# Transformer block with graph attention, feed-forward, top-k similarity attention and routed experts

A Trainium2 kernel in raw Bass, and a series of changes to it. Each change is traced through the code, then its result is given.

The kernel places T = 8 row tiles of 128 tokens in SBUF and works on two halves of HT = 4 tiles. The tensor, scalar and vector engines each carry out their own part of the stages in `SCHEDULE`, and named semaphores such as `xn_ready`, `xnT_done` and `flag_ready` order the engines between stages. The tensor engine writes the eight banks of `PS`, the scalar engine copies or activates out of them, and the vector engine does normalisation, selection and residual sums in `xr`. A Python generator, `below`, emits the top-k threshold search in pieces, which `search` places between other vector stages according to `FILL`. Runtime flags send the graph attention and the search to slower general code when their fast forms do not hold, and the routed experts run last in a loop over pairs of blocks.

## The inputs

The reference program's inputs, by name, type and shape:

~~~text
x: float32 [4, 256, 256]
ctx_512: float32 [4, 256, 64]
g_xattn: float32 [2]
g_ffn: float32 [2]
L0_xattn_W0: float32 [8, 64, 32]
L0_xattn_a_self0: float32 [8, 32]
L0_xattn_a_neigh0: float32 [8, 32]
L0_xattn_b0: float32 [8, 32]
L0_xattn_W1: float32 [8, 256, 32]
L0_xattn_a_self1: float32 [8, 32]
L0_xattn_a_neigh1: float32 [8, 32]
L0_xattn_b1: float32 [8, 32]
L0_ffn_gate_w: float32 [704, 256]
L0_ffn_up_w: float32 [704, 256]
L0_ffn_down_w: float32 [256, 704]
L0_ffn_gate_s: float32 [704]
L0_ffn_up_s: float32 [704]
L0_ffn_down_s: float32 [256]
L1_xattn_Wq: float32 [64, 64]
L1_xattn_Wk: float32 [64, 64]
L1_xattn_gamma_raw: float32 []
L1_ffn_gate_w: float32 [8, 256]
L1_ffn_w1: float32 [8, 512, 256]
L1_ffn_w2: float32 [8, 256, 512]
L1_ffn_w3: float32 [8, 512, 256]
~~~

## The kernel

This version passes the check below. Parts that the changes do not touch are left out, as marked.

~~~python
from contextlib import ExitStack
import concourse.bass as bass
from concourse import mybir
F32, I32, U32, BF16 = mybir.dt.float32, mybir.dt.int32, mybir.dt.uint32, mybir.dt.bfloat16
ALU = mybir.AluOpType
ACT = mybir.ActivationFunctionType
AX = mybir.AxisListType
P = 128
B, N, C = 4, 256, 256
T = B * N // P
D = 64
H, FO = 8, 32
WX = H * FO + 2 * H
INTER = 704
IT = -(-INTER // P)
E, F = 8, 512
TOPK = max(1, int(N * 0.3))
ROUNDS = -(-TOPK // 8)
GUESS, AIM, SLOPES = 0.524, TOPK - 9, (100.0, 140.0)
HUGE = 2.0 ** 100
SLOTS = 2 * B * N
NB = SLOTS // P + E - 1
NL = NB + 2
PAIRS_MIN, PAIRS_MAX = SLOTS // P // 2, (NB - 1) // 2
PAD = 4096
HT = T // 2
HN = HT * P
EPS = 1e-5
BIG = 1e10
LEAD, ULPS, LOGIT = 2e4, 2.0 ** -21, 2000.0
def rows(ap):
    n = 1
    for s in ap.shape:
        n *= s
    flat = ap if len(ap.shape) == 1 else ap.rearrange("a b -> (a b)")
    return flat.rearrange("(a n) -> a n", a=1).to_broadcast([P, n])
def build(nc, x_in, ctx_in, ctxT_in, g_xattn, g_ffn, gamma, w0_in, w0T_in, b0_in, w1_in, w1T_in, a_in, b1_in,
          gw_in, uw_in, dw_in, gs_in, us_in, ds_in, wq_in, wk_in, rg_in, e1_in, e3_in, e2_in,
          out, force_general=False):
    xn3_dram = nc.dram_tensor("xn3_rows", [B * N, C], F32, kind="Internal").ap()
    ctx = ExitStack()
    with ctx:
        def sb(name, shape, dt=F32):
            return ctx.enter_context(nc.sbuf_tensor(name, shape, dt))
        def sem(name):
            return ctx.enter_context(nc.semaphore(name))
        PS = ctx.enter_context(nc.psum_tensor("PS", [P, 8, 512], F32))
# ... lines 48 to 141 left out
        O = sb("O", [P, 2, T, E])
# ... lines 143 to 167 left out
        RH = sb("RH", [P, 6, 2 * T, NL], BF16)
# ... lines 169 to 267 left out
        up1_done = sem("up1_done")
        up3_done = sem("up3_done")
        silu_tanh = sem("silu_tanh")
        w_ready = sem("w_ready")
        gated = sem("gated")
        hhT_done = sem("hhT_done")
        hhT_copied = sem("hhT_copied")
        y_done = sem("y_done")
        y_scaled = sem("y_scaled")
        sidx_set = sem("sidx_set")
        scattered = [sem(f"scattered{q}") for q in range(2)]
        CONSTS = 15
        BANK = (6, 4)
        WARM_UP, WARM_UP_FFN = 12, 10
        PARTS = ((0, HT), (HT, HT // 2), (HT + HT // 2, HT // 2))
        TURN_BANK = (6, 0, 2)
        SCHEDULE = ([("queries", 0), ("pick", 0), ("graph_hot", 0), ("pick", 1), ("graph_first", 0),
                     ("graph_hidden", 0), ("hidden_elu", 0), ("sims", 0), ("graph_hot", 1), ("spread", 0),
                     ("logits", 0),
                     ("scales", 0), ("graph_first", 1), ("count", 0), ("graph_feat", 0), ("move", 1),
                     ("graph_hidden", 1), ("hidden_elu", 1), ("count", 1), ("graph_out", 0),
                     ("graph_feat", 1), ("graph_elu", 0), ("move", 2), ("graph_out", 1),
                     ("sigmoids", 0),
                     ("graph_check", 0), ("norm_ffn", 0), ("turn_ffn", 0), ("graph_elu", 1), ("graph_check", 1)]
                    + [("ffn_up", 0, 0), ("ffn_up", 0, 1), ("norm_ffn", 1), ("ffn_up", 0, 2),
                       ("ffn_up", 0, 3), ("ffn_up", 0, 4), ("turn_ffn", 1), ("ffn_up", 0, 5), ("lost", 0),
                       ("keep", 0), ("keep", 1)]
                    + [("ffn_down", 0), ("kept", 0), ("attn_stats", 0), ("ffn_up", 1, 0), ("attn", 0),
                       ("moe_stats", 0), ("ffn_up", 1, 1), ("norm_moe", 0), ("ffn_up", 1, 2), ("turn_moe", 0),
                       ("ffn_up", 1, 3), ("router", 0), ("ffn_up", 1, 4), ("choices", 0), ("ffn_up", 1, 5),
                       ("kept", 1)]
                    + [("ffn_down", 1), ("attn_stats", 1), ("ffn_down", 2), ("attn_stats", 2), ("attn", 1),
                       ("moe_stats", 1), ("attn", 2), ("moe_stats", 2), ("norm_moe", 1), ("turn_moe", 1),
                       ("norm_moe", 2), ("turn_moe", 2), ("router", 1), ("router", 2), ("choices", 1),
                       ("choices", 2)])
        order = lambda names: {stage: n for n, stage in enumerate(s for s in SCHEDULE if s[0] in names)}
        LN = order(("pick", "norm_ffn", "attn_stats", "moe_stats"))
        XT = order(("turn_ffn", "turn_moe"))
        HEAD_STEPS = 12
        PRE_STEPS, MID_STEPS, POST_STEPS = 3, 7, 5
        BATCH_STEPS = PRE_STEPS + MID_STEPS + POST_STEPS + 2 * H * HEAD_STEPS
        def pairs_in_use(engine):
            engine.wait_ge(blocks_ready, 1)
            return engine.value_load(blocks[0:1, 1:2], min_val=PAIRS_MIN, max_val=PAIRS_MAX)
# ... lines 312 to 333 left out
            def load_expert(e):
                for w, src in ((e1, e1_in), (e3, e3_in), (e2, e2_in)):
                    sp.dma_start(w[:, e * 1024:(e + 1) * 1024], src[e]).then_inc(experts_loaded, 16)
# ... lines 337 to 355 left out
        def _(pool):
            done = [0]
            def own(ins):
                done[0] += 1
                ins.then_inc(pool_done, 1)
                pool.wait_ge(pool_done, done[0])
            pool.memset(ones[:, :], 1.0).then_inc(consts, 1)
            pool.memset(nhalf[:, :], -0.5).then_inc(consts, 1)
            pool.memset(one8[:, :], 1.0).then_inc(consts, 1)
# ... lines 365 to 392 left out
            def gather(j, q):
                pool.tensor_copy(gidx[q][:, :], idsu[:, bass.ds(j, 1)]).then_inc(gidx_set, 1)
                pool.wait_ge(gidx_set, j + 1)
                pool.sem_inc(pool_passed)
                pool.indirect_dma_start(
                    out=xg[q], out_offset=None, in_=xn3_dram,
                    in_offset=bass.IndirectOffsetOnAxis(ap=gidx[q][:, 0:1], axis=0),
                    bounds_check=bound, oob_is_err=False).then_inc(gathered[q], 16)
# ... lines 401 to 440 left out
        def _(act):
# ... lines 442 to 453 left out
            def queries(h):
                for q in range(2):
                    act.wait_ge(qk_done, q + 1)
                    act.activation(th[0:D, q, :], PS[0:D, q, :], copy).then_inc(qk_copied, 1)
                for q in range(2):
                    act.wait_ge(qk_done, q + 3)
                    act.activation(hT[0:D, q, :], PS[0:D, 2 + q, :], copy).then_inc(qk_copied, 1)
            def sims(h):
                for q in range(4):
                    act.wait_ge(sim_done, q + 1)
                    act.activation(sim[:, 2 * q:2 * q + 2, :], PS[:, q, :].rearrange("p (a n) -> p a n", a=2),
                                   copy, scale=1.0 / 16.0).then_inc(sim_copied, 1)
            def logits(h):
                act.wait_ge(wa_done, 1)
                act.activation(w0x[:, H * FO:WX], PS[0:D, 0, 0:2 * H], copy)
                act.activation(w1x[:, :, H * FO:WX], PS[:, 0, 2 * H:6 * H].rearrange("p (k n) -> p k n", k=2),
                               copy).then_inc(wa_copied, 1)
                act.wait_ge(st0_done, 1)
                act.activation(st0[:, :, :], PS[:, 1, 0:T * 2 * H].rearrange("p (t n) -> p t n", t=T),
                               copy).then_inc(st0_copied, 1)
            def count(n):
                act.wait_ge(guess_ready, n + 1)
                for t in range(T):
                    ins = act.activation(a2[:, t, :], sim[:, t, :], ACT.Sign, bias=bar[:, n, t:t + 1],
                                         accum_out=signs[:, t:t + 1])
                ins.then_inc(row_counted, 1)
            def sigmoids(h):
                act.wait_ge(row_counted, 2)
                act.activation(a2[:, :, :], sim[:, :, :], ACT.Tanh, scale=0.5).then_inc(act_done, 1)
                act.wait_ge(act_done, 1)
                act.activation(a2[:, :, :], a2[:, :, :], copy, bias=1.0).then_inc(sig_ready, 1)
            def graph_hot(h):
                for b in range(2):
                    act.wait_ge(hotT_done, 2 * h + b + 1)
                    act.activation(hotT[h][:, b, :, :], PS[:, BANK[h] + b, :].rearrange("p (m n) -> p m n", m=2),
                                   copy).then_inc(hotT_copied, 1)
            def graph_first(h):
                act.wait_ge(g0_done, h + 1)
                act.activation(g0T[h][:, :], PS[0:D, BANK[h], :], copy).then_inc(g0_copied, 1)
            def graph_hidden(h):
                act.wait_ge(gat_loaded, 16 * 4)
                act.wait_ge(h0_done, h + 1)
                for k in range(2):
                    ins = act.activation(z[h][:, k * HN:(k + 1) * HN], PS[:, BANK[h] + k, :], ACT.Exp, bias=b0[:, k:k + 1])
                ins.then_inc(h0_exp, 1)
            def graph_feat(h):
                for i in range(HT):
                    act.wait_ge(feat_done, HT * h + i + 1)
                    act.activation(feat[h][:, i, :], PS[:, BANK[h] + i % 2, 0:WX], copy).then_inc(feat_copied, 1)
            def graph_out(h):
                act.wait_ge(out1_done, h + 1)
                act.activation(z[h][:, :], PS[:, BANK[h]:BANK[h] + 2, :].rearrange("p b n -> p (b n)"), ACT.Exp).then_inc(out1_exp, 1)
            def general_path(h):
                sem_g = general[h]
                with act.Fori(0, 2) as b:
                    start = b * BATCH_STEPS + 1
                    for at in (PRE_STEPS, PRE_STEPS + H * HEAD_STEPS + MID_STEPS):
                        with act.Fori(0, H) as hd:
# ... lines 512 to 514 left out
                            act.activation(gEa[:, 1, :], gEb[:, 1, :], ACT.Exp, bias=gnm[:, 1:2],
                                           accum_out=gsum[:, 1:2]).then_inc(sem_g, 1)
                        act.wait_ge(sem_g, start + (at + H * HEAD_STEPS + 2))
                        act.activation(gEb[:, :, :], gEa[:, :, :], ACT.Exp).then_inc(sem_g, 1)
                act.wait_ge(sem_g, 1 + 2 * BATCH_STEPS)
            def graph_check(h):
                act.wait_ge(flag_ready, h + 1)
                r = act.value_load(flag[0:1, h:h + 1], min_val=0, max_val=1)
                with act.If(r):
                    general_path(h)
            def turn_ffn(h):
                act.wait_ge(xnT_done, XT["turn_ffn", h] + 1)
                act.activation(xnT[:, h, :, :], PS[:, 6:8, :], copy).then_inc(xnT_copied, 1)
            def turn_moe(p):
                t, n = PARTS[p]
                bank, at = TURN_BANK[p], (t % HT) * P
                act.wait_ge(xnT_done, XT["turn_moe", p] + 1)
                act.wait_ge(ffn_u_done, IT * (t // HT + 1))
                act.activation(xnT[:, t // HT, :, at:at + n * P], PS[:, bank:bank + 2, 0:n * P], copy)\
                   .then_inc(xnT_copied, 1)
            def ffn_up(h, it):
                n = h * IT + it
                M = min(P, INTER - it * P)
# ... lines 538 to 554 left out
            def copy_xgT(j, q):
                act.wait_ge(xgT_done, j + 1)
                act.activation(xgT[q], PS[:, 4, q * 256:(q + 1) * 256].rearrange("p (k n) -> p k n", k=2),
                               copy).then_inc(xgT_copied, 1)
            def silu(j, q):
                act.wait_ge(up1_done, j + 1)
                act.activation(th[:, q, :], PS[:, q, :], ACT.Tanh, scale=0.5).then_inc(silu_tanh, 1)
            def copy_hhT(j, q):
                act.wait_ge(hhT_done, j + 1)
                act.activation(hhT[q], PS[:, 5, :], copy).then_inc(hhT_copied, 1)
            def scale_y(j, q):
                act.wait_ge(y_done, j + 1)
                act.wait_ge(coef_ready, 1)
                act.activation(yv[q], PS[:, 6 + q, 0:C], copy,
                               scale=coef[:, bass.ds(j, 1)]).then_inc(y_scaled, 1)
# ... lines 570 to 572 left out
            def pair(i, first=False):
                for q in range(2):
# ... lines 575 to 584 left out
                    scale_y(j - 1, other)
            pair(0, first=True)
            pairs = pairs_in_use(act)
            with act.Fori(1, pairs) as i:
# ... lines 589 to 593 left out
        def _(dve):
            done = [0]
            def own(ins):
                done[0] += 1
                ins.then_inc(dve_done, 1)
                dve.wait_ge(dve_done, done[0])
            def mark(ins):
                done[0] += 1
                ins.then_inc(dve_done, 1)
                return done[0]
            def after(n):
                dve.wait_ge(dve_done, n)
            def stats(src, tiles=HT, at=0):
                for i in range(tiles):
                    ins = dve.bn_stats(stat[:, at + i, :], src[:, i, :])
                own(ins)
                for i in range(tiles):
                    ins = dve.bn_aggr(mv[:, at + i, :], stat[:, at + i, :])
                own(ins)
                dve.tensor_scalar(veps[:, at:at + tiles], mv[:, at:at + tiles, 1], EPS, None, ALU.add)\
                   .then_inc(var_ready, 1)
            def deviations(n):
                search(FILL.get(("deviation", n), 0))
                dve.wait_ge(rstd_ready, n + 1)
            FILL = {("move", 2): 1, ("deviation", LN["norm_ffn", 0]): 1, ("graph_check", 1): 6,
                    ("deviation", LN["norm_ffn", 1]): 2, ("ffn_up", 0, 0): 4, ("ffn_up", 0, 1): 2,
                    ("ffn_up", 0, 2): 1, ("ffn_up", 0, 3): 2, ("ffn_up", 0, 4): 3, ("ffn_up", 0, 5): 2}
            def half(t, h):
                return t[:, h * HT:(h + 1) * HT, :]
            def spread(h):
                dve.wait_ge(sim_copied, 4)
                for t in range(T):
                    ins = dve.bn_stats(row_stat[:, t, :], sim[:, t, :])
                own(ins)
                for t in range(T):
                    ins = dve.bn_aggr(row_mv[:, t, :], row_stat[:, t, :])
                ins.then_inc(row_var_ready, 1)
                dve.wait_ge(row_dev_ready, 1)
                own(dve.scalar_tensor_tensor(out=guess[:, :], in0=row_dev[:, :], scalar=-GUESS, in1=row_mv[:, :, 0],
                                             op0=ALU.mult, op1=ALU.subtract))
                dve.tensor_copy(bar[:, 0, :], guess[:, :]).then_inc(guess_ready, 1)
            def move(n):
                dve.wait_ge(row_counted, n)
                own(dve.tensor_scalar(step[:, :], signs[:, :], 0.5 / SLOPES[n - 1],
                                      (N / 2 - AIM) / SLOPES[n - 1], ALU.mult, ALU.add))
                own(dve.tensor_tensor(step[:, :], step[:, :], row_dev[:, :], ALU.mult))
                own(dve.tensor_tensor(guess[:, :], guess[:, :], step[:, :], ALU.subtract))
                dve.tensor_copy(bar[:, n, :], guess[:, :]).then_inc(guess_ready, 1)
            def below():
                own(dve.tensor_scalar(guess[:, :], guess[:, :], -1.0, None, ALU.mult))
                for t in range(0, T, 2):
                    pair = ((0, t), (1, t + 1))
                    for q, i in pair:
                        n = mark(dve.tensor_scalar(work[:, q, :], sim[:, i, :], guess[:, i:i + 1], 0.0, ALU.is_ge,
                                                   ALU.add, accum_out=above[:, i:i + 1]))
                    yield
                    after(n)
                    for q, i in pair:
                        n = mark(dve.scalar_tensor_tensor(out=work[:, q, :], in0=work[:, q, :], scalar=-HUGE,
                                                          in1=sim[:, i, :], op0=ALU.mult, op1=ALU.add))
                    yield
                    after(n)
                    for q, i in pair:
                        n = mark(dve.max(out=top16[:, i, 0:8], in_=work[:, q, :]))
                    yield
                    after(n)
                    for q, i in pair:
                        n = mark(dve.match_replace(out=work[:, q, :], in_to_replace=top16[:, i, 0:8],
                                                   in_values=work[:, q, :], imm_value=-HUGE))
                    yield
                    after(n)
                    for q, i in pair:
                        n = mark(dve.max(out=top16[:, i, 8:16], in_=work[:, q, :]))
                    yield
                    after(n)
                own(dve.tensor_scalar(above[:, :], above[:, :], -1.0, float(TOPK - 1), ALU.mult, ALU.add))
                own(dve.tensor_tensor(which[:, :, :], iota_16[:, :].unsqueeze(1).to_broadcast([P, T, 16]),
                                      above[:, :].unsqueeze(2).to_broadcast([P, T, 16]), ALU.is_equal))
                own(dve.tensor_reduce(found[:, 0, :], which[:, :, :], AX.X, ALU.add))
                own(dve.tensor_tensor(which[:, :, :], which[:, :, :], top16[:, :, :], ALU.mult))
                own(dve.tensor_reduce(bar[:, 3, :], which[:, :, :], AX.X, ALU.add))
                own(dve.tensor_reduce(found[:, 1, 0:1], found[:, 0, :], AX.X, ALU.min))
                dve.tensor_scalar(found[:, 1, 1:2], found[:, 1, 0:1], -1.0, 1.0 if not force_general else 2.0,
                                  ALU.mult, ALU.add).then_inc(found_ready, 1)
                yield
            searching = below()
            STEPS = 5 * (T // 2) + 1
            steps_done = [0]
            def search(n):
                while n and steps_done[0] < STEPS:
                    next(searching)
                    steps_done[0] += 1
                    n -= 1
            def search_in_full():
                one = 2 * ROUNDS
                for t in range(T):
                    for r in range(ROUNDS):
                        src = work[:, 0, :] if r else sim[:, t, :]
                        if t or r:
                            dve.wait_ge(full_search, t * one + 2 * r)
                        dve.max(out=top8[:, :], in_=src).then_inc(full_search, 1)
                        dve.wait_ge(full_search, t * one + 2 * r + 1)
                        if r < ROUNDS - 1:
                            dve.match_replace(out=work[:, 0, :], in_to_replace=top8[:, :], in_values=src,
                                              imm_value=-HUGE).then_inc(full_search, 1)
                    k = (TOPK - 1) % 8
                    dve.tensor_copy(bar[:, 3, t:t + 1], top8[:, k:k + 1]).then_inc(full_search, 1)
                dve.wait_ge(full_search, T * one)
            def keep(h):
                if h == 0:
                    search(STEPS)
                    dve.wait_ge(lost_counted, 1)
                    dve.tensor_scalar(flag[:, 2:3], PS[:, 6, 0:1], 1.0, None, ALU.min).then_inc(lost_ready, 1)
                    dve.wait_ge(lost_ready, 1)
                    with dve.If(dve.value_load(flag[0:1, 2:3], min_val=0, max_val=1)):
                        search_in_full()
                    dve.wait_ge(sig_ready, 1)
                for t in range(h * HT, (h + 1) * HT):
                    dve.scalar_tensor_tensor(out=a2[:, t, :], in0=sim[:, t, :], scalar=bar[:, 3, t:t + 1],
                                             in1=a2[:, t, :], op0=ALU.is_ge, op1=ALU.mult).then_inc(a2_ready, 1)
            def pick(h):
                if h == 0:
                    dve.wait_ge(consts, CONSTS)
                dve.wait_ge(x_loaded[h], 16)
                stats(half(x, h))
                deviations(LN["pick", h])
                for i in range(HT):
                    ins = dve.tensor_scalar(mask[h][:, i, :], x[:, h * HT + i, :], mv[:, i, 0:1],
# ... lines 722 to 735 left out
                own(dve.tensor_tensor(good[:, h, 0:HT], lead[:, 1, :], lead[:, 0, :], ALU.is_gt))
            def scales(h):
                dve.wait_ge(gates_tanh, 1)
                own(dve.tensor_scalar(cc[:, 0:1], tg[:, 4:5], 0.5, 0.5, ALU.mult, ALU.add))
# ... lines 740 to 744 left out
                own(dve.tensor_tensor(cgu[:, :], hgs[:, :], us[:, :], ALU.mult))
                dve.tensor_scalar(dsr[:, :], dsr[:, :], tg[:, 2:3], None, ALU.mult).then_inc(scales_ready, 1)
            def hidden_elu(h):
                dve.wait_ge(h0_exp, h + 1)
                own(dve.tensor_scalar(z[h][:, :], z[h][:, :], 1.0, 1.0, ALU.min, ALU.subtract))
                for k in range(2):
                    ins = dve.scalar_tensor_tensor(out=h0T[h][:, k, :], in0=PS[:, BANK[h] + k, :],
                                                   scalar=b0[:, k:k + 1], in1=z[h][:, k * HN:(k + 1) * HN], op0=ALU.add, op1=ALU.max)
                ins.then_inc(h0_ready, 1)
            def graph_feat(h):
                dve.wait_ge(feat_copied, HT * (h + 1))
                dve.wait_ge(st0_copied, 1)
# ... lines 757 to 765 left out
                dve.tensor_scalar(gmin[:, h, 1:2], gmin[:, h, 0:1], -1.0, 1.0 if not force_general else 2.0,
                                  ALU.mult, ALU.add).then_inc(good_ready, 1)
            def graph_elu(h):
                dve.wait_ge(out1_exp, h + 1)
                own(dve.tensor_scalar(z[h][:, :], z[h][:, :], 1.0, 1.0, ALU.min, ALU.subtract))
                own(dve.tensor_tensor(z[h][:, :], PS[:, BANK[h]:BANK[h] + 2, :].rearrange("p b n -> p (b n)"),
                                      z[h][:, :], ALU.max))
            def add_graph(h):
                xh = half(xr, h).rearrange("p t c -> p (t c)")
                dve.scalar_tensor_tensor(out=xh, in0=z[h][:, :], scalar=tg[:, 0:1], in1=xh,
                                         op0=ALU.mult, op1=ALU.add).then_inc(graph_over, 1)
                dve.wait_ge(graph_over, h + 1)
            def general_path(h):
                g = general[h]
                dve.memset(gnm[:, :], 0.0).then_inc(g, 1)
                def step(at, ins):
                    ins.then_inc(g, 1)
                def heads(start, at, b):
                    with dve.Fori(0, H) as hd:
# ... lines 785 to 803 left out
                        dve.wait_ge(g, k + 5)
                        dve.tensor_reduce(gnm[:, :], gEb[:, :, :], AX.X, ALU.max, negate=True).then_inc(g, 1)
                        dve.wait_ge(g, k + 7)
                        dve.reciprocal(grs[:, :], gsum[:, :]).then_inc(g, 1)
# ... lines 808 to 810 left out
                        for m in range(2):
                            ins = dve.tensor_scalar(gout[:, m, bass.ds(hd * FO, FO)],
                                                    PS[:, 6, m * FO:(m + 1) * FO], grs[:, m:m + 1], None, ALU.mult)
                        ins.then_inc(g, 1)
                with dve.Fori(0, 2) as b:
# ... lines 816 to 823 left out
                    for m in range(2):
                        ins = dve.tensor_scalar(gEa[:, m, :], PS[:, 6, m * N:(m + 1) * N], b0[:, m:m + 1], 0.0,
                                                ALU.add, ALU.min)
                    ins.then_inc(g, 1)
                    dve.wait_ge(g, k + 3)
                    dve.tensor_scalar(gEa[:, :, :], gEb[:, :, :], -1.0, None, ALU.add).then_inc(g, 1)
                    dve.wait_ge(g, k + 4)
                    for m in range(2):
# ... lines 832 to 840 left out
                    dve.tensor_tensor(gout[:, :, :], gout[:, :, :], b1[:, :].unsqueeze(1).to_broadcast([P, 2, C]),
                                      ALU.add).then_inc(g, 1)
                    dve.wait_ge(g, k + 1)
                    dve.tensor_scalar(gEa[:, :, :], gout[:, :, :], 0.0, None, ALU.min).then_inc(g, 1)
                    dve.wait_ge(g, k + 3)
                    dve.tensor_scalar(gEa[:, :, :], gEb[:, :, :], -1.0, None, ALU.add).then_inc(g, 1)
                    dve.wait_ge(g, k + 4)
                    dve.tensor_tensor(z[h][:, bass.ds(b * (2 * C), 2 * C)].rearrange("p (a c) -> p a c", a=2),
                                      gEa[:, :, :], gout[:, :, :], ALU.max).then_inc(g, 1)
                dve.wait_ge(g, 1 + 2 * BATCH_STEPS)
            def graph_check(h):
                dve.wait_ge(bad_counted, h + 1)
                dve.tensor_scalar(flag[:, h:h + 1], PS[:, 3, 0:1], 1.0, None, ALU.min).then_inc(flag_ready, 1)
                dve.wait_ge(flag_ready, h + 1)
                r = dve.value_load(flag[0:1, h:h + 1], min_val=0, max_val=1)
                with dve.If(r):
                    general_path(h)
                add_graph(h)
            def normalise(t, tiles):
                for i in range(t % HT, t % HT + tiles):
                    ins = dve.tensor_scalar(xn[:, i, :], xr[:, t - t % HT + i, :], mv[:, i, 0:1], rstd[:, i:i + 1],
                                            ALU.subtract, ALU.mult)
                return ins
            def norm_ffn(h):
                if h == 1:
                    dve.wait_ge(xnT_done, 1)
                stats(half(xr, h))
                deviations(LN["norm_ffn", h])
                normalise(h * HT, HT).then_inc(xn_ready, 1)
            def ffn_up(h, it):
                n = h * IT + it
                M = min(P, INTER - it * P)
# ... lines 873 to 881 left out
            def ffn_down(p):
                t, n = PARTS[p]
                bank = 4 + (t % HT) // 2
                y = z[0][:, 0:n * C]
                xp = xr[:, t:t + n, :].rearrange("p t c -> p (t c)")
                dve.wait_ge(down_done, p + 1)
                dve.tensor_tensor(y.rearrange("p (t c) -> p t c", t=n),
                                  PS[:, bank:bank + n // 2, :].rearrange("p b (t c) -> p (b t) c", t=2),
                                  dsr[:, :].unsqueeze(1).to_broadcast([P, n, C]), ALU.mult).then_inc(down_read, 1)
                dve.wait_ge(down_read, p + 1)
                own(dve.tensor_tensor(xp, xp, y, ALU.add))
            def attn_stats(p):
                t, n = PARTS[p]
                stats(xr[:, t:t + n, :], n, t % HT)
            def kept(h):
                dve.wait_ge(a2T_done, h + 1)
                own(dve.tensor_tensor(z[1][:, :], half(a2, h).rearrange("p t c -> p (t c)"),
                                      PS[:, 6:8, :].rearrange("p b c -> p (b c)"), ALU.add))
            def attn(p):
                t, n = PARTS[p]
                deviations(LN["attn_stats", p])
                cols = slice(t % HT, t % HT + n)
                own(dve.tensor_scalar(rs[:, 0, 0:n], rstd[:, cols], cc[:, 2:3], None, ALU.mult))
                dve.scalar_tensor_tensor(out=rs[:, 1, 0:n], in0=mv[:, cols, 0], scalar=-1.0, in1=rs[:, 0, 0:n],
                                         op0=ALU.mult, op1=ALU.mult)
                own(dve.tensor_scalar(rs[:, 2, 0:n], rs[:, 0, 0:n], 1.0, None, ALU.add))
                for i in range(n):
                    ins = dve.tensor_scalar(xr[:, t + i, :], xr[:, t + i, :], rs[:, 2, i:i + 1],
                                            rs[:, 1, i:i + 1], ALU.mult, ALU.add)
                own(ins)
                xp = xr[:, t:t + n, :].rearrange("p t c -> p (t c)")
                dve.scalar_tensor_tensor(out=xp, in0=z[1][:, (t % HT) * C:(t % HT + n) * C],
                                         scalar=cc[:, 3:4], in1=xp, op0=ALU.mult, op1=ALU.add)\
                   .then_inc(x3_ready, 1)
                dve.wait_ge(x3_ready, p + 1)
            def moe_stats(p):
                t, n = PARTS[p]
                stats(xr[:, t:t + n, :], n, t % HT)
            def norm_moe(p):
                t, n = PARTS[p]
                if p == 0:
                    dve.wait_ge(xnT_done, XT["turn_ffn", 1] + 1)
                else:
                    dve.wait_ge(rows_stored, 16)
                    dve.wait_ge(xnT_done, XT["turn_moe", 0] + 1)
                deviations(LN["moe_stats", p])
                normalise(t, n).then_inc(xn_ready, 1)
            def choices(p):
                t0, n = PARTS[p]
                dve.wait_ge(scores_done, p + 1)
                dve.tensor_copy(sc[:, t0:t0 + n, :], PS[:, TURN_BANK[p], 0:n * E].rearrange("p (t e) -> p t e", t=n))\
                   .then_inc(scores_read, 1)
                dve.wait_ge(scores_read, p + 1)
                for t in range(t0, t0 + n):
                    ins = dve.max(out=mx8[:, t, :], in_=sc[:, t, :])
                own(ins)
                for t in range(t0, t0 + n):
                    ins = dve.max_index(out=ix8[:, t, :], in_max=mx8[:, t, :], in_values=sc[:, t, :])
                own(ins)
            steps = dict(pick=pick, spread=spread, move=move, keep=keep, kept=kept, scales=scales, hidden_elu=hidden_elu, graph_feat=graph_feat,
                         graph_elu=graph_elu, graph_check=graph_check, norm_ffn=norm_ffn, ffn_up=ffn_up,
                         ffn_down=ffn_down, attn_stats=attn_stats, attn=attn, moe_stats=moe_stats, norm_moe=norm_moe,
                         choices=choices)
            for stage in SCHEDULE:
                name, *at = stage
                if name in steps:
                    steps[name](*at)
                search(FILL.get(stage, 0))
            own(dve.tensor_copy(idxf[:, :, :], ix8[:, :, 0:2]))
            by_choice = lambda ap: ap.rearrange("p t k -> p k t").unsqueeze(3).to_broadcast([P, 2, T, E])
            flat4 = lambda a: a[:, :, :, :].rearrange("p k t e -> p (k t e)")
            both = lambda a: a.unsqueeze(1).to_broadcast([P, 2, T, E])
# ... lines 954 to 962 left out
            own(ins)
            dve.tensor_scalar(flat4(Dk), flat4(Dk), 0.0, None, ALU.max).then_inc(d_ready, 1)
            dve.wait_ge(d_ready, 1)
            own(dve.tensor_scalar(second[:, :, :], O[:, 0], 0.5, None, ALU.is_lt))
            dve.wait_ge(count_done, 1)
            own(dve.tensor_tensor_scan(run[:, :, :].rearrange("p e t -> p (e t)"),
# ... lines 969 to 1008 left out
            own(dve.tensor_reduce(eblk[:, :], ecmp[:, :, :], AX.X, ALU.add))
            dve.tensor_scalar(eoff[:, :], eblk[:, :], float(E - 1), 1024.0, ALU.min, ALU.mult).then_inc(eoff_ready, 1)
            own(dve.tensor_copy(blocks[:, 0:1], incl[:, E - 1:E]))
            dve.tensor_scalar(blocks[:, 1:2], blocks[:, 0:1], 1, None, ALU.logical_shift_right)\
# ... lines 1013 to 1042 left out
            def gate(j, me):
                dve.wait_ge(silu_tanh, j + 1)
                dve.scalar_tensor_tensor(out=wbuf[:, me, :], in0=th[:, me, :], scalar=1.0, in1=PS[:, me, :],
                                         op0=ALU.add, op1=ALU.mult).then_inc(w_ready, 1)
                dve.wait_ge(w_ready, j + 1)
                dve.wait_ge(up3_done, j + 1)
                dve.tensor_tensor(hh[me], wbuf[:, me, :], PS[:, 2 + me, :], ALU.mult).then_inc(gated, 1)
            gate(0, 0)
            def pair(i, first=False):
                for q in range(2):
                    j = i * 2 + (1 + q)
                    if q or not first:
                        dve.wait_ge(hhT_done, j - 1)
                    gate(j, (q + 1) % 2)
# ... lines 1057 to 1060 left out
        def _(pe):
            def open_clock_gate(n):
                for _ in range(n):
                    pe.matmul(PS[:, 7, 0:P], ones[:, :], ident[:, :], start=True, stop=True)
            def queries(h):
                pe.wait_ge(qk_loaded, 48)
                for n, w in ((0, wq), (1, wk)):
                    for q in range(2):
                        pe.matmul(PS[0:D, 2 * n + q, :], w[:, :], ctxT[:, q * 512:(q + 1) * 512],
                                  start=True, stop=True).then_inc(qk_done, 1)
            def sims(h):
                pe.wait_ge(qk_copied, 4)
# ... lines 1073 to 1110 left out
            def graph_hidden(h):
                pe.wait_ge(g0_copied, h + 1)
                pe.wait_ge(gat_loaded, 16 * 4)
                for k in range(2):
                    mm = pe.matmul(PS[:, BANK[h] + k, :], w0x[:, k * P:(k + 1) * P], g0T[h][:, :], start=True, stop=True)
                mm.then_inc(h0_done, 1)
            def graph_feat(h):
                pe.wait_ge(h0_ready, h + 1)
                for i in range(HT):
# ... lines 1120 to 1136 left out
            def general_path(h):
# ... lines 1138 to 1157 left out
                with pe.Fori(0, 2) as b:
                    start = b * BATCH_STEPS + 1
                    pe.wait_ge(g, start + 1)
                    for m in range(2):
                        mm = pe.matmul(PS[:, 6 + m, 0:WX], gctxT[:, m * P:(m + 1) * P], w0x[:, :],
                                       start=True, stop=True)
                    mm.then_inc(g, 1)
                    heads(start, PRE_STEPS)
# ... lines 1166 to 1171 left out
                    mm.then_inc(g, 1)
                    pe.wait_ge(g, k + 5)
                    for m in range(2):
                        for kk in range(2):
                            mm = pe.matmul(PS[:, 6 + m, 0:WX], gout[:, kk, m * P:(m + 1) * P], w1x[:, kk, :],
                                           start=(kk == 0), stop=(kk == 1))
                    mm.then_inc(g, 1)
                    heads(start, PRE_STEPS + H * HEAD_STEPS + MID_STEPS)
                pe.wait_ge(g, 1 + 2 * BATCH_STEPS)
            def graph_check(h):
                pe.wait_ge(good_ready, h + 1)
                pe.wait_ge(sim_copied, 4)
                pe.matmul(PS[:, 3, 0:1], ones[:, :], gmin[:, h, 1:2], start=True, stop=True).then_inc(bad_counted, 1)
                if h == 1:
                    pe.wait_ge(xnT_copied, 1)
                pe.wait_ge(flag_ready, h + 1)
                r = pe.value_load(flag[0:1, h:h + 1], min_val=0, max_val=1)
                with pe.If(r):
                    general_path(h)
            def turn_tokens(n, bank, at, tiles):
                pe.wait_ge(xn_ready, n + 1)
                for i in range(tiles):
                    for k in range(2):
                        mm = pe.transpose(PS[:, bank + k, i * P:(i + 1) * P], xn[:, at + i, k * P:(k + 1) * P],
                                          ident[:, :])
                mm.then_inc(xnT_done, 1)
            def turn_ffn(h):
                if h == 0:
                    open_clock_gate(WARM_UP_FFN)
                turn_tokens(XT["turn_ffn", h], 6, 0, HT)
                if h == 0:
                    pe.wait_ge(ffn_loaded, 16 * 7)
            def ffn_up(h, it):
                n = h * IT + it
                M = min(P, INTER - it * P)
                if n >= 2:
                    pe.wait_ge(ffn_h_ready, n - 1)
                if it == 0:
                    pe.wait_ge(xnT_copied, XT["turn_ffn", h] + 1)
                for w, bank, ready in ((gw, n % 2, ffn_g_done), (uw, 2 + n % 2, ffn_u_done)):
                    for k in range(2):
                        mm = pe.matmul(PS[0:M, bank, :], w[:, k, it * P:it * P + M], xnT[:, h, k, :],
                                       start=(k == 0), stop=(k == 1))
                    mm.then_inc(ready, 1)
            def ffn_down(p):
# ... lines 1217 to 1220 left out
                for i in range(t % HT, t % HT + n):
                    for it in range(IT):
                        K = min(P, INTER - it * P)
# ... lines 1224 to 1227 left out
            def lost(h):
                pe.wait_ge(xnT_copied, XT["turn_ffn", 1] + 1)
                pe.wait_ge(found_ready, 1)
                pe.matmul(PS[:, 6, 0:1], ones[:, :], found[:, 1, 1:2], start=True, stop=True).then_inc(lost_counted, 1)
            def kept(h):
                pe.wait_ge(xnT_copied, XT["turn_ffn", 1] + 1)
                if h == 1:
                    pe.wait_ge(scores_read, 1)
                pe.wait_ge(a2_ready, HT * (h + 1))
                for b in range(2):
                    for m in range(2):
                        for n in range(2):
                            mm = pe.transpose(PS[:, 6 + b, m * 256 + n * P:m * 256 + (n + 1) * P],
                                              a2[:, h * HT + 2 * b + n, m * P:(m + 1) * P], ident[:, :])
                mm.then_inc(a2T_done, 1)
            def turn_moe(p):
                t, n = PARTS[p]
                turn_tokens(XT["turn_moe", p], TURN_BANK[p], t % HT, n)
# ... lines 1246 to 1266 left out
            Os_flat = Os[:, :, :].rearrange("p e t -> p (e t)")
            pe.matmul(PS[:, 4, 0:E * T], ones[:, :], Os_flat, start=True, stop=True).then_inc(count_done, 1)
            pe.matmul(PS[:, 5, 0:E * T], before[:, :], Os_flat, start=True, stop=True).then_inc(rank_done, 1)
            def block_list(v, first, n_cols):
                pe.wait_ge(rh_ready, v + 1)
# ... lines 1272 to 1279 left out
            def turn_x(j, q):
                for k in range(2):
                    mm = pe.transpose(PS[:, 4, q * 256 + k * P:q * 256 + (k + 1) * P], xg[q][:, k * P:(k + 1) * P],
                                      ident[:, :])
                mm.then_inc(xgT_done, 1)
            def up(w, bank, q, at, ready):
                for k in range(2):
                    mm = pe.matmul(PS[:, bank + q, :], xgT[q][:, k, :], w[:, bass.ds(at + k * F, F)],
                                   start=(k == 0), stop=(k == 1))
                mm.then_inc(ready, 1)
            def turn_h(j, q):
                pe.wait_ge(gated, j + 1)
                for k in range(4):
                    mm = pe.transpose(PS[:, 5, k * P:(k + 1) * P], hh[q][:, k * P:(k + 1) * P], ident[:, :])
                mm.then_inc(hhT_done, 1)
            def down(j, q, at):
                pe.wait_ge(hhT_copied, j + 1)
                for k in range(4):
                    mm = pe.matmul(PS[:, 6 + q, 0:C], hhT[q][:, k * P:(k + 1) * P],
                                   e2[:, bass.ds(at + k * C, C)], start=(k == 0), stop=(k == 3))
                mm.then_inc(y_done, 1)
            def expert(j):
                return pe.value_load(eoff[0:1, bass.ds(j, 1)], min_val=0, max_val=(E - 1) * 1024)
# ... lines 1303 to 1344 left out
_OUT = "out_0_dram"
def kernel(**inputs):
# ... lines 1347 to 1351 left out
    def columns(v):
        return np.concatenate([v, np.zeros(pad, v.dtype)]).reshape(IT, P).T
    def by_head(layer):
        a = np.zeros((H, FO, 2, H), i["L0_xattn_a_self0"].dtype)
        for n, name in enumerate(("self", "neigh")):
            for h in range(H):
                a[h, :, n, h] = i[f"L0_xattn_a_{name}{layer}"][h]
        return a.reshape(H * FO, 2 * H)
    def expert(w, k):
        e, n, kp = w.shape
        return w.reshape(e, n, k, P).transpose(0, 3, 2, 1).reshape(e, P, k * n)
# ... lines 1363 to 1381 left out
    args = [nc.dram_tensor(k, v.shape, mybir.dt.from_np(v.dtype), kind="ExternalInput").ap()
            for k, v in arrays.items()]
    args.append(nc.dram_tensor(_OUT, [B * N, C], F32, kind="ExternalOutput").ap())
# ... lines 1385 to 1388 left out
~~~

## The check

Each version is built for the chip and then run in the instruction-level simulator with its race detector on. The run must end, and the outputs must be finite and agree with the reference within bounds. A version can fail by a data race (a PSUM bank conflict among them), a semaphore race, a deadlock, NaN or inf, wrong values, a read of memory that it has not written, or a refusal by the build. The simulator fills memory that was never written with NaN and refuses most reads of bytes that still belong to an earlier tile.

## Change 1, to the kernel above

~~~diff
--- before.py
+++ after.py
@@ -277,6 +277,7 @@
         sidx_set = sem("sidx_set")
         scattered = [sem(f"scattered{q}") for q in range(2)]
         CONSTS = 15
+        BAD_BANK = (3, 6)
         BANK = (6, 4)
         WARM_UP, WARM_UP_FFN = 12, 10
         PARTS = ((0, HT), (HT, HT // 2), (HT + HT // 2, HT // 2))
@@ -288,8 +289,8 @@
                      ("graph_hidden", 1), ("hidden_elu", 1), ("count", 1), ("graph_out", 0),
                      ("graph_feat", 1), ("graph_elu", 0), ("move", 2), ("graph_out", 1),
                      ("sigmoids", 0),
-                     ("graph_check", 0), ("norm_ffn", 0), ("turn_ffn", 0), ("graph_elu", 1), ("graph_check", 1)]
-                    + [("ffn_up", 0, 0), ("ffn_up", 0, 1), ("norm_ffn", 1), ("ffn_up", 0, 2),
+                     ("graph_check", 0), ("norm_ffn", 0), ("turn_ffn", 0), ("graph_elu", 1)]
+                    + [("ffn_up", 0, 0), ("ffn_up", 0, 1), ("graph_check", 1), ("ffn_up", 0, 2), ("norm_ffn", 1),
                        ("ffn_up", 0, 3), ("ffn_up", 0, 4), ("turn_ffn", 1), ("ffn_up", 0, 5), ("lost", 0),
                        ("keep", 0), ("keep", 1)]
                     + [("ffn_down", 0), ("kept", 0), ("attn_stats", 0), ("ffn_up", 1, 0), ("attn", 0),
@@ -615,9 +616,8 @@
             def deviations(n):
                 search(FILL.get(("deviation", n), 0))
                 dve.wait_ge(rstd_ready, n + 1)
-            FILL = {("move", 2): 1, ("deviation", LN["norm_ffn", 0]): 1, ("graph_check", 1): 6,
-                    ("deviation", LN["norm_ffn", 1]): 2, ("ffn_up", 0, 0): 4, ("ffn_up", 0, 1): 2,
-                    ("ffn_up", 0, 2): 1, ("ffn_up", 0, 3): 2, ("ffn_up", 0, 4): 3, ("ffn_up", 0, 5): 2}
+            FILL = {("norm_ffn", 0): 2, ("graph_elu", 1): 1, ("norm_ffn", 1): 1, ("ffn_up", 0, 0): 1,
+                    ("ffn_up", 0, 1): 1, ("ffn_up", 0, 2): 1, ("ffn_up", 0, 3): 1, ("ffn_up", 0, 4): 9}
             def half(t, h):
                 return t[:, h * HT:(h + 1) * HT, :]
             def spread(h):
@@ -644,9 +644,9 @@
                 for t in range(0, T, 2):
                     pair = ((0, t), (1, t + 1))
                     for q, i in pair:
-                        n = mark(dve.tensor_scalar(work[:, q, :], sim[:, i, :], guess[:, i:i + 1], 0.0, ALU.is_ge,
-                                                   ALU.add, accum_out=above[:, i:i + 1]))
-                    yield
+                        ins = dve.tensor_scalar(work[:, q, :], sim[:, i, :], guess[:, i:i + 1], 0.0, ALU.is_ge, ALU.add,
+                                                accum_out=above[:, i:i + 1])
+                        n = mark(ins)
                     after(n)
                     for q, i in pair:
                         n = mark(dve.scalar_tensor_tensor(out=work[:, q, :], in0=work[:, q, :], scalar=-HUGE,
@@ -655,7 +655,6 @@
                     after(n)
                     for q, i in pair:
                         n = mark(dve.max(out=top16[:, i, 0:8], in_=work[:, q, :]))
-                    yield
                     after(n)
                     for q, i in pair:
                         n = mark(dve.match_replace(out=work[:, q, :], in_to_replace=top16[:, i, 0:8],
@@ -677,7 +676,7 @@
                                   ALU.mult, ALU.add).then_inc(found_ready, 1)
                 yield
             searching = below()
-            STEPS = 5 * (T // 2) + 1
+            STEPS = 2 * (T // 2) + 1
             steps_done = [0]
             def search(n):
                 while n and steps_done[0] < STEPS:
@@ -850,7 +849,7 @@
                 dve.wait_ge(g, 1 + 2 * BATCH_STEPS)
             def graph_check(h):
                 dve.wait_ge(bad_counted, h + 1)
-                dve.tensor_scalar(flag[:, h:h + 1], PS[:, 3, 0:1], 1.0, None, ALU.min).then_inc(flag_ready, 1)
+                dve.tensor_scalar(flag[:, h:h + 1], PS[:, BAD_BANK[h], 0:1], 1.0, None, ALU.min).then_inc(flag_ready, 1)
                 dve.wait_ge(flag_ready, h + 1)
                 r = dve.value_load(flag[0:1, h:h + 1], min_val=0, max_val=1)
                 with dve.If(r):
@@ -1181,9 +1180,10 @@
             def graph_check(h):
                 pe.wait_ge(good_ready, h + 1)
                 pe.wait_ge(sim_copied, 4)
-                pe.matmul(PS[:, 3, 0:1], ones[:, :], gmin[:, h, 1:2], start=True, stop=True).then_inc(bad_counted, 1)
                 if h == 1:
                     pe.wait_ge(xnT_copied, 1)
+                pe.matmul(PS[:, BAD_BANK[h], 0:1], ones[:, :], gmin[:, h, 1:2], start=True, stop=True)\
+                  .then_inc(bad_counted, 1)
                 pe.wait_ge(flag_ready, h + 1)
                 r = pe.value_load(flag[0:1, h:h + 1], min_val=0, max_val=1)
                 with pe.If(r):
~~~

The change moves `graph_check` of half 1 between the `ffn_up` stages with its count in bank 6, and regroups the search with new `FILL`, fewer yields and a smaller `STEPS`. Two things are to be checked: whether bank 6 is free from the `bad_counted` matmul until the read into `flag`, and whether `STEPS` calls carry `below` through to its `found_ready` increment.

The tensor engine's `graph_check(1)` waits for `xnT_copied` at 1, which the scalar engine raises when `turn_ffn(0)` has copied `PS[:, 6:8, :]`. After the matmul it stops at `pe.wait_ge(flag_ready, h + 1)`, for 2, which the vector engine's read of bank 6 raises. `ffn_up` writes banks 0 to 3, and `turn_ffn(1)` stands behind that wait. Bank 6 is free for the count.

`below` now holds three yields per pair: after `scalar_tensor_tensor`, after `match_replace`, and after the second `max`. Four pairs make 12, and the closing yield is the 13th. `STEPS` is 2 * 4 + 1 = 9, and `search` stops there whatever `FILL` or `search(STEPS)` asks. The ninth `next` ends at the third yield of the pair t = 4, so the pair t = 6 and the tail with `.then_inc(found_ready, 1)` are never emitted.

The tensor engine's `lost(0)` waits for `found_ready` at 1, which nothing raises, so its matmul never raises `lost_counted`. The vector engine's `keep(0)` waits for `lost_counted` at 1. Neither engine can move: the kernel deadlocks.

Verdict: it deadlocks.

Result: the version deadlocked.

~~~text
DeadlockException: Deadlock detected!
simulate(): machine quiescent with 47 timeline(s) still parked — deadlock:
  core 0 I-145: parked on SemWait { wait: SyncWait { sync_type: semaphore, id: 116, ant_name: Some("var_ready"), wait_mode: sem_ge_imm, wait_value: Some(5), wait_reg: None }, receive_overhead_ns: 35 }
  core 0 I-147: parked on DeviceAcquire { device: Engine { engine: Pool, component: WAIT_STAGE }, role: OTHER, parts: DeviceParts { mask: 65535, mode: 0 } }
  core 0 I-149: parked on DeviceAcquire { device: Engine { engine: Pool, component: WAIT_STAGE }, role: OTHER, parts: DeviceParts { mask: 65535, mode: 0 } }
  core 0 I-1501: parked on SemWait { wait: SyncWait { sync_type: semaphore, id: 128, ant_name: Some("lost_counted"), wait_mode: sem_ge_imm, wait_value: Some(1), wait_reg: None }, receive_overhead_ns: 7 }
[cut]
~~~

## Change 2, to the kernel above

~~~diff
--- before.py
+++ after.py
@@ -277,6 +277,7 @@
         sidx_set = sem("sidx_set")
         scattered = [sem(f"scattered{q}") for q in range(2)]
         CONSTS = 15
+        BAD_BANK = (3, 6)
         BANK = (6, 4)
         WARM_UP, WARM_UP_FFN = 12, 10
         PARTS = ((0, HT), (HT, HT // 2), (HT + HT // 2, HT // 2))
@@ -615,9 +616,8 @@
             def deviations(n):
                 search(FILL.get(("deviation", n), 0))
                 dve.wait_ge(rstd_ready, n + 1)
-            FILL = {("move", 2): 1, ("deviation", LN["norm_ffn", 0]): 1, ("graph_check", 1): 6,
-                    ("deviation", LN["norm_ffn", 1]): 2, ("ffn_up", 0, 0): 4, ("ffn_up", 0, 1): 2,
-                    ("ffn_up", 0, 2): 1, ("ffn_up", 0, 3): 2, ("ffn_up", 0, 4): 3, ("ffn_up", 0, 5): 2}
+            FILL = {("norm_ffn", 0): 2, ("graph_elu", 1): 1, ("norm_ffn", 1): 1, ("ffn_up", 0, 0): 1,
+                    ("ffn_up", 0, 1): 1, ("ffn_up", 0, 2): 1, ("ffn_up", 0, 3): 1, ("ffn_up", 0, 4): 9}
             def half(t, h):
                 return t[:, h * HT:(h + 1) * HT, :]
             def spread(h):
@@ -644,9 +644,9 @@
                 for t in range(0, T, 2):
                     pair = ((0, t), (1, t + 1))
                     for q, i in pair:
-                        n = mark(dve.tensor_scalar(work[:, q, :], sim[:, i, :], guess[:, i:i + 1], 0.0, ALU.is_ge,
-                                                   ALU.add, accum_out=above[:, i:i + 1]))
-                    yield
+                        ins = dve.tensor_scalar(work[:, q, :], sim[:, i, :], guess[:, i:i + 1], 0.0, ALU.is_ge, ALU.add,
+                                                accum_out=above[:, i:i + 1])
+                        n = mark(ins)
                     after(n)
                     for q, i in pair:
                         n = mark(dve.scalar_tensor_tensor(out=work[:, q, :], in0=work[:, q, :], scalar=-HUGE,
@@ -655,7 +655,6 @@
                     after(n)
                     for q, i in pair:
                         n = mark(dve.max(out=top16[:, i, 0:8], in_=work[:, q, :]))
-                    yield
                     after(n)
                     for q, i in pair:
                         n = mark(dve.match_replace(out=work[:, q, :], in_to_replace=top16[:, i, 0:8],
@@ -664,7 +663,6 @@
                     after(n)
                     for q, i in pair:
                         n = mark(dve.max(out=top16[:, i, 8:16], in_=work[:, q, :]))
-                    yield
                     after(n)
                 own(dve.tensor_scalar(above[:, :], above[:, :], -1.0, float(TOPK - 1), ALU.mult, ALU.add))
                 own(dve.tensor_tensor(which[:, :, :], iota_16[:, :].unsqueeze(1).to_broadcast([P, T, 16]),
@@ -677,7 +675,7 @@
                                   ALU.mult, ALU.add).then_inc(found_ready, 1)
                 yield
             searching = below()
-            STEPS = 5 * (T // 2) + 1
+            STEPS = 2 * (T // 2) + 1
             steps_done = [0]
             def search(n):
                 while n and steps_done[0] < STEPS:
@@ -850,7 +848,7 @@
                 dve.wait_ge(g, 1 + 2 * BATCH_STEPS)
             def graph_check(h):
                 dve.wait_ge(bad_counted, h + 1)
-                dve.tensor_scalar(flag[:, h:h + 1], PS[:, 3, 0:1], 1.0, None, ALU.min).then_inc(flag_ready, 1)
+                dve.tensor_scalar(flag[:, h:h + 1], PS[:, BAD_BANK[h], 0:1], 1.0, None, ALU.min).then_inc(flag_ready, 1)
                 dve.wait_ge(flag_ready, h + 1)
                 r = dve.value_load(flag[0:1, h:h + 1], min_val=0, max_val=1)
                 with dve.If(r):
@@ -1181,9 +1179,10 @@
             def graph_check(h):
                 pe.wait_ge(good_ready, h + 1)
                 pe.wait_ge(sim_copied, 4)
-                pe.matmul(PS[:, 3, 0:1], ones[:, :], gmin[:, h, 1:2], start=True, stop=True).then_inc(bad_counted, 1)
                 if h == 1:
                     pe.wait_ge(xnT_copied, 1)
+                pe.matmul(PS[:, BAD_BANK[h], 0:1], ones[:, :], gmin[:, h, 1:2], start=True, stop=True)\
+                  .then_inc(bad_counted, 1)
                 pe.wait_ge(flag_ready, h + 1)
                 r = pe.value_load(flag[0:1, h:h + 1], min_val=0, max_val=1)
                 with pe.If(r):
~~~

The change places half 1's bad count in bank 6 behind the `xnT_copied` wait, removes three yields per pair from `below`, and sets new `STEPS` and `FILL`. Two things are to be checked: whether the yields left in `below` match `STEPS` so that `found_ready` is incremented, and whether `turn_ffn`'s contents of bank 6 have been read before the `bad_counted` matmul overwrites them.

Each pair in `below` keeps two yields, one after `scalar_tensor_tensor` and one after `match_replace`. With T = 8 there are four pairs, so 8 yields, and the closing one is the ninth; `STEPS` is 2 * 4 + 1 = 9. The ninth `next` runs the last `max`, the tail and `.then_inc(found_ready, 1)`. `FILL` brings the count to 2 after `norm_ffn(0)`, 3 after `graph_elu(1)`, 6 after `norm_ffn(1)`, 8 after `ffn_up(0, 3)` and 9 after `ffn_up(0, 4)`. So `found_ready` is raised before `keep(0)` waits for `lost_counted`. Every `after(n)` remains, so the results inside a pair are still waited for.

`turn_ffn(0)` puts transposes in banks 6 and 7. The scalar engine copies `PS[:, 6:8, :]` and only then raises `xnT_copied`. The tensor engine waits for that value 1 before it issues the `bad_counted` matmul into bank 6, so nothing unread is overwritten. The vector engine reads `BAD_BANK[1]`, which is 6, after `bad_counted` reaches 2, and the tensor engine waits for `flag_ready` at 2 before `turn_ffn(1)` can refill the bank.

Verdict: it passes the check.

Result: the version passed the check.

## Change 3, on top of change 2

~~~diff
--- before.py
+++ after.py
@@ -289,8 +289,8 @@
                      ("graph_hidden", 1), ("hidden_elu", 1), ("count", 1), ("graph_out", 0),
                      ("graph_feat", 1), ("graph_elu", 0), ("move", 2), ("graph_out", 1),
                      ("sigmoids", 0),
-                     ("graph_check", 0), ("norm_ffn", 0), ("turn_ffn", 0), ("graph_elu", 1), ("graph_check", 1)]
-                    + [("ffn_up", 0, 0), ("ffn_up", 0, 1), ("norm_ffn", 1), ("ffn_up", 0, 2),
+                     ("graph_check", 0), ("norm_ffn", 0), ("turn_ffn", 0), ("graph_elu", 1)]
+                    + [("ffn_up", 0, 0), ("ffn_up", 0, 1), ("graph_check", 1), ("ffn_up", 0, 2), ("norm_ffn", 1),
                        ("ffn_up", 0, 3), ("ffn_up", 0, 4), ("turn_ffn", 1), ("ffn_up", 0, 5), ("lost", 0),
                        ("keep", 0), ("keep", 1)]
                     + [("ffn_down", 0), ("kept", 0), ("attn_stats", 0), ("ffn_up", 1, 0), ("attn", 0),
@@ -616,8 +616,9 @@
             def deviations(n):
                 search(FILL.get(("deviation", n), 0))
                 dve.wait_ge(rstd_ready, n + 1)
-            FILL = {("norm_ffn", 0): 2, ("graph_elu", 1): 1, ("norm_ffn", 1): 1, ("ffn_up", 0, 0): 1,
-                    ("ffn_up", 0, 1): 1, ("ffn_up", 0, 2): 1, ("ffn_up", 0, 3): 1, ("ffn_up", 0, 4): 9}
+            FILL = {("move", 2): 1, ("deviation", LN["norm_ffn", 0]): 1, ("graph_check", 1): 6,
+                    ("deviation", LN["norm_ffn", 1]): 2, ("ffn_up", 0, 0): 4, ("ffn_up", 0, 1): 2,
+                    ("ffn_up", 0, 2): 1, ("ffn_up", 0, 3): 2, ("ffn_up", 0, 4): 3, ("ffn_up", 0, 5): 2}
             def half(t, h):
                 return t[:, h * HT:(h + 1) * HT, :]
             def spread(h):
~~~

The change moves `graph_check` of half 1 and `norm_ffn` of half 1 later among the `ffn_up` stages, and gives `FILL` back its earlier keys and counts. Two things are to be checked: whether the search steps that `FILL` now places start only after `move` has finished with `guess`, and whether all engines meet consistent semaphore counts and `PS` banks in the new `SCHEDULE` order.

`move(2)` updates `guess` under `own` and then copies it to `bar[:, 2, :]`. The stage loop calls `steps[name](*at)` before `search(FILL.get(stage, 0))`, so the negation of `guess` that opens `below` is queued behind that copy. Both instructions walk the same T = 8 columns, and the kernel above, which passes the check, issues them in the same order. No later `move` exists. The count goes to 1 there, 2 in `norm_ffn(0)`, 6 after `ffn_up(0, 0)`, 8 after `ffn_up(0, 1)`, and 9 after `graph_check(1)`. Two yields in four pairs plus the closing one are 9, equal to `STEPS`, so `found_ready` is raised before `lost(0)` needs it.

The order among the stages counted in `LN` and `XT` is unchanged, so those wait values hold. `graph_check(1)` needs `good_ready` at 2 and `xnT_copied` at 1, both from earlier stages. Its count uses bank 6 while `ffn_up` writes banks 0 to 3, and the tensor engine goes on after `flag_ready` reaches 2. `norm_ffn(1)` still follows `graph_check(1)`, whose `add_graph` completes half 1 of `xr`, and still precedes `turn_ffn(1)`, which waits for `xn_ready` at 2.

Verdict: it passes the check.

Result: the version passed the check.
